# A change to a kernel

A Trainium2 kernel in raw Bass. Each change is traced through the code before it is run; then its result is given, and at the end why.

## The inputs

From the reference program:

~~~python
kernel_name = 'mk_gnn_resnorm_d1_gnn_r32_e8a216'
_drawn_inputs = setup_inputs
def setup_inputs(seed: int=0):
    np.random.seed(seed)
    _w = jnp.asarray
    def _rec_inputs():
        import jax
        import jax.numpy as jnp
        _gk = jax.random.key(seed)
        x = -0.0005121 + 1.001 * jax.random.normal(jax.random.fold_in(_gk, 1), (3125, 64), jnp.float32)
        _s = jax.random.randint(jax.random.fold_in(_gk, 2), (25000,), 0, 3125, jnp.int32)
        _d = jax.random.randint(jax.random.fold_in(_gk, 3), (25000,), 0, 3125, jnp.int32)
        _loop = jnp.arange(3125, dtype=jnp.int32)
        src = jnp.concatenate([_s, _d, _loop])
        dst = jnp.concatenate([_d, _s, _loop])
        _o = jnp.argsort(dst, stable=True)
        src = src[_o]
        dst = dst[_o]
        edge_weight1 = jax.random.uniform(jax.random.fold_in(_gk, 12), (53125, 1), jnp.float32, 0.0, 0.999999)
        return (x, src, dst, edge_weight1)
    x, src, dst, edge_weight1 = _rec_inputs()
    def _L0_gnn_setup():
        import jax, jax.numpy as jnp
        import numpy as np
        N_NODES = 50000
        N_EDGES = 25000
        NODE_NF = 64
        HIDDEN_NF = 128
        def _linear_params(key, fan_in, fan_out):
            kw, kb = jax.random.split(key)
            bound = 1.0 / np.sqrt(fan_in)
            W = jax.random.uniform(kw, (fan_in, fan_out), minval=-bound, maxval=bound, dtype=jnp.float32)
            b = jax.random.uniform(kb, (fan_out,), minval=-bound, maxval=bound, dtype=jnp.float32)
            return (W, b)
        key = jax.random.key(seed)
        ks = jax.random.split(key, 8)
        h = jax.random.normal(ks[0], (N_NODES, NODE_NF), dtype=jnp.float32)
        row = jax.random.randint(ks[1], (N_EDGES,), 0, N_NODES)
        col = jax.random.randint(ks[2], (N_EDGES,), 0, N_NODES)
        dist = jax.random.uniform(ks[3], (N_EDGES, 1), dtype=jnp.float32)
        eW1, eb1 = _linear_params(ks[4], 2 * NODE_NF + 1, HIDDEN_NF)
        eW2, eb2 = _linear_params(ks[5], HIDDEN_NF, HIDDEN_NF)
        nW1, nb1 = _linear_params(ks[6], HIDDEN_NF + NODE_NF, HIDDEN_NF)
        nW2, nb2 = _linear_params(ks[7], HIDDEN_NF, NODE_NF)
        return {'h': h, 'row': row, 'col': col, 'dist': dist, 'eW1': eW1, 'eb1': eb1, 'eW2': eW2, 'eb2': eb2, 'nW1': nW1, 'nb1': nb1, 'nW2': nW2, 'nb2': nb2}
    _L0_gnn_all = _L0_gnn_setup()
    _L0_gnn_in = {k: v for k, v in _L0_gnn_all.items() if k in ('eW1', 'eb1', 'eW2', 'eb2', 'nW1', 'nb1', 'nW2', 'nb2')}
    del _L0_gnn_all
    return {'x': x, 'src': src, 'dst': dst, 'edge_weight1': edge_weight1, 'L0_gnn_eW1': _L0_gnn_in['eW1'], 'L0_gnn_eb1': _L0_gnn_in['eb1'], 'L0_gnn_eW2': _L0_gnn_in['eW2'], 'L0_gnn_eb2': _L0_gnn_in['eb2'], 'L0_gnn_nW1': _L0_gnn_in['nW1'], 'L0_gnn_nb1': _L0_gnn_in['nb1'], 'L0_gnn_nW2': _L0_gnn_in['nW2'], 'L0_gnn_nb2': _L0_gnn_in['nb2']}
def setup_inputs(seed=0):
    import zlib
    import numpy as np
    out = dict(_drawn_inputs(seed))
    spreads = {}
    factors = {'edge_weight1': 39.441, 'L0_gnn_nb1': 4.257}
    for name, (base, spread) in spreads.items():
        noise = np.random.default_rng([zlib.crc32(name.encode()), seed]).standard_normal(out[name].shape)
        drawn = base * np.exp(spread * noise) if base else spread * noise
        out[name] = jnp.asarray(drawn.astype(out[name].dtype))
    for name, factor in factors.items():
        out[name] = (out[name] * factor).astype(out[name].dtype)
    return out
~~~

## The kernel

This version passes the check below. Parts that the changes do not touch are left out, as marked.

~~~python
from contextlib import ExitStack
import concourse.bass as bass
from concourse import mybir
F32 = mybir.dt.float32
BF16 = mybir.dt.bfloat16
I32 = mybir.dt.int32
ALU = mybir.AluOpType
ACT = mybir.ActivationFunctionType
AX = mybir.AxisListType
ENG = mybir.EngineType
NODES, NF, HID = 3125, 64, 128
EDGES = 53125
LO = 125
WIN = NODES // LO
EP = 125
ECOL = EDGES // EP
SLOT = 128
GT = 4
SPLITS = 3
EPS = 1e-5
ROUND = 1.5 * 2.0 ** 23
LOAD = [50, 30, 40, 42, 54, 52, 52, 52, 53]
CHUNKS = len(LOAD)
COL0 = [sum(LOAD[:k]) for k in range(CHUNKS)]
EVEN = [n + n % 2 for n in LOAD]
LEFT = WIN * (SLOT - 1)
def full_tiles(k):
    n = (EP * LOAD[k] + (LEFT if k else 0)) // SLOT
    return n + 1 - n % 2
FULL = [full_tiles(k) for k in range(CHUNKS)]
COLS = [n + WIN for n in FULL]
SURE = [-(-(EP * sum(LOAD[:k + 1]) - LEFT) // SLOT) for k in range(CHUNKS)]
FLUSH = EDGES // SLOT
TILES = FLUSH + WIN
GROUPS = TILES // GT
TABLE = 512
CMAX, NMAX, BATCH = max(COLS), max(EVEN), 6
V = 4
MERGED = 4
HALF = WIN // 2 + 1
WSPLIT = [(0, HALF), (HALF, WIN)]
RING = 6
HOT_RING = 5
SORTS = 3
TURNED = 3
ENC = 8192
TAG = 1 << 29
assert sum(LOAD) == ECOL and TILES % GT == 0 and all(n % 2 == 0 for n in LOAD[:-1]) and V * CMAX <= 512
assert all(EP * COL0[k] // SLOT + FULL[k] <= TABLE for k in range(CHUNKS)) and EP * max(LOAD) + SLOT <= 8000
def chunk_of(g):
    for k in range(CHUNKS):
        if GT * (g + 1) <= SURE[k]:
            return k
    return CHUNKS - 1
def batches(k):
    return [(a, min(BATCH, LOAD[k] - a)) for a in range(0, LOAD[k], BATCH)]
MATCH, SCAN, TOTAL, OFFSET, SUM, SLOTS, DEST, WINDOW, SORT, READ, CARRY, CLOSE, ENCODE, NODES_OF, NODE_X, RESIDUAL, CARRIED = (
    "match", "scan", "total", "offset", "sum", "slots", "dest", "window", "sort", "read", "carry", "close", "encode",
    "nodes_of", "node_x", "residual", "carried")
VECTOR, TENSOR = {}, {}
def at(table, step, *parts):
    table.setdefault(step, []).extend(parts)
def sorts(k, hots, steps):
    for i, (v, t) in enumerate(zip(hots, steps)):
        at(VECTOR, v, (SORT, k, i))
        at(TENSOR, t, (SORT, k, i))
        HOT_STEP.append(v)
    assert len(hots) == len(steps) == len(batches(k))
HOT_STEP = [-1] * len(batches(0))
# ... lines 70 to 131 left out
CODED = {0: (0, COL0[1]), 1: (COL0[1], COL0[2]), 2: (COL0[2], COL0[3]), 3: (COL0[3], ECOL)}
CODED_STEP = {5: 2, 12: 3}
CARRY_AT = {s + 1: k for s, parts in TENSOR.items() for name, k, i in parts if name == CARRY}
SORT_STEP = [-1] * len(batches(0)) + [s for s in sorted(TENSOR) for name, k, i in TENSOR[s] if name == SORT]
SIGNALLED = [n for n, s in enumerate(SORT_STEP) if s < 0 or n + SORTS < len(HOT_STEP) and HOT_STEP[n + SORTS] < s + 2]
BAT0 = [sum(len(batches(j)) for j in range(k)) for k in range(CHUNKS)]
FLUSH_GROUP = FLUSH // GT
TIGHT = FLUSH_GROUP - 4
SPANS = [(max(0, GT * n - FLUSH % GT), GT * n + GT - FLUSH % GT) for n in range(TILES // GT - FLUSH_GROUP)]
assert SPANS[-1][1] == WIN
PAIRS = [(b, min(b + 2, WIN)) for b in range(0, WIN, 2)]
PAIR_SPANS = [(a, min(a + 4, len(PAIRS))) for a in range(0, len(PAIRS), 4)]
PARTS = [(s, b, min(b + 4, WIN)) for s in range(1, SPLITS) for b in range(0, WIN, 4)]
USE_PQ = len(PAIR_SPANS)
USE_PARTS = USE_PQ + len(PAIRS)
USES = USE_PARTS + len(PARTS)
def part_use(s, b1):
    if s == 0:
        return USE_PQ + (b1 + 1) // 2 - 1
    return USE_PARTS + PARTS.index((s, (b1 - 1) // 4 * 4, b1))
OUT_SPANS = [(0, SPANS[1][1])] + SPANS[2:]
OUTS = len(OUT_SPANS)
LAST_SPLIT = [(0, 13), (13, 21), (21, WIN)]
ACT_SQUARES = (1, 3)
SUMMED = (2, 4, 1, 3, 5)
ROWS = [(0, 112), (112, LO)]
def build(nc, x, src, dst, edge_weight, eW1, eb1, eW2, eb2, nW1, nb1, nW2, nb2, out):
    with ExitStack() as ctx:
        def sb(name, shape, dt=F32):
            return ctx.enter_context(nc.sbuf_tensor(name, shape, dt))
        def ps(name, shape, dt=F32):
            return ctx.enter_context(nc.psum_tensor(name, shape, dt))
        def sem(name):
            return ctx.enter_context(nc.semaphore(name))
        q_table = nc.dram_tensor("q_table", [NODES, HID], F32).ap()
# ... lines 167 to 169 left out
        iota_f = sb("iota_f", [128, 512])
# ... lines 171 to 175 left out
        four_p = sb("four_p", [128, 1])
        ident_f = sb("ident_f", [128, 128])
        ident_b = sb("ident_b", [128, 128], BF16)
        minus_b = sb("minus_b", [128, 128], BF16)
        pick_b = sb("pick_b", [SPLITS, SPLITS * SPLITS], BF16)
        before = sb("before", [128, 128])
        ones = sb("ones", [128, 128])
        ones3 = sb("ones3", [SPLITS, 128], BF16)
        w1_sb = sb("w1_sb", [2 * NF, 2, 2, HID])
        eb1_sb = sb("eb1_sb", [HID, 1])
        w2_sb = sb("w2_sb", [HID, HID])
        bw_in = sb("bw_in", [1, 2, HID])
        bw_part = sb("bw_part", [SPLITS, 2, SPLITS, HID], BF16)
        b2_rows = sb("b2_rows", [SPLITS, GT, HID], BF16)
        n1x_sb = sb("n1x_sb", [2 * NF, 2, HID])
        n1a_sb = sb("n1a_sb", [HID, HID])
        nb1_sb = sb("nb1_sb", [HID, 1])
# ... lines 193 to 207 left out
        win_b = sb("win_b", [EP, ECOL + 1], BF16)
# ... lines 209 to 217 left out
        total, run_end, run_prev, rank, carried, summed, rounded, tiles, tiles_upto, base = (
            sb(name, [EP, WIN]) for name in (
                "total", "run_end", "run_prev", "rank", "carried", "summed", "rounded", "tiles", "tiles_upto", "base"))
# ... lines 221 to 258 left out
        turn_ps = ps("turn_ps", [128, 512])
# ... lines 260 to 267 left out
        def bank_of(k):
            return k % 2 if k else 1
        one_ps = [t[0:EP, 511:512] for t in flat_ps]
        pre_ps = [ps(f"pre_ps{i}", [128, 512]) for i in range(2)]
        e_ps = [ps(f"e_ps{i}", [128, 512]) for i in range(2)]
        seg_ps = ps("seg_ps", [128, 512])
        y_banks = [e_ps[1], turn_ps, pre_ps[0], e_ps[0], turn_ps, pre_ps[0]]
        hid_banks = [flat_ps[0], flat_ps[1]] * 3 + [flat_ps[0]]
        work_ps = [pre_ps[0], pre_ps[1], e_ps[0], e_ps[1]]
        names = ("src_in src_rest_in dst_in w_landed x_in w1_in b2_in_sem w2_in nodes_in iotas_ready fills_ready zeros_ready "
                 "v_done ident_ready consts_ready agg_clear work_ready work_read wc_in "
                 "b2_ps_ready b2_copied q_stored enc_ready load_ready "
                 "totals_ready offsets_ready dest_ready dests_ready upto_ready window_ready window_read rest_ready restT_ready "
                 "to_ready hots_ready sort_mm sorted_ready index_ready sort_read w_split w_full w_parted "
                 "hot_ready w_placed hotT_ps_ready hotT_ready hot32_ready step_ready pre_ready h1_ready e_ready e2_ready seg_ready "
                 "agg_added agg_whole hx_ps_ready hx_ready x_centred hid_ps_ready hid_summed hid_ready y_ready y_read ln_var ln_squared ln_squares ln_sd ln_done ln_inverse ln_first out_stored").split()
        (src_in, src_rest_in, dst_in, w_landed, x_in, w1_in, b2_in_sem, w2_in, nodes_in, iotas_ready, fills_ready, zeros_ready,
         v_done, ident_ready, consts_ready, agg_clear, work_ready, work_read, wc_in,
         b2_ps_ready, b2_copied, q_stored, enc_ready, load_ready,
         totals_ready, offsets_ready, dest_ready, dests_ready, upto_ready, window_ready, window_read, rest_ready, restT_ready,
         to_ready, hots_ready, sort_mm, sorted_ready, index_ready, sort_read, w_split, w_full, w_parted,
         hot_ready, w_placed, hotT_ps_ready, hotT_ready, hot32_ready, step_ready, pre_ready, h1_ready, e_ready, e2_ready, seg_ready,
         agg_added, agg_whole, hx_ps_ready, hx_ready, x_centred, hid_ps_ready, hid_summed, hid_ready, y_ready, y_read, ln_var, ln_squared, ln_squares, ln_sd, ln_done, ln_inverse, ln_first, out_stored) = (
            sem(n) for n in names)
        rows_in = [sem(f"rows_in{i}") for i in range(RING)]
        HOTS = [2 if k < MERGED else 1 + V for k in range(CHUNKS) for _ in batches(k)]
        FILLS = 7
        def first_done(m):
            return (step_ready, m + 1) if m <= TIGHT else (pre_ready, m - TIGHT)
        def second_done(m):
            return (step_ready, m + 3) if m < TIGHT - 1 else (e_ready, m - TIGHT + 2)
        def seg_done(m):
            return (step_ready, m + 5) if m < TIGHT - 3 else (seg_ready, m - TIGHT + 4)
        def turn_done(g):
            return (hotT_ps_ready, g + 1) if g < 2 else (step_ready, g - 1) if g - 2 <= TIGHT else (hotT_ps_ready, g - TIGHT)
        def table(t, t0, n, width):
            flat = t[:].rearrange("p t e -> p (t e)")
            at = slice(t0 * width, (t0 + n) * width) if isinstance(t0, int) else bass.ds(t0 * width, n * width)
            return flat[:, at].rearrange("p (t e) -> p t e", e=width)
        def windows_of(t, n):
            b0, b1 = SPANS[n]
            return t[:, 0:(b1 - b0) * LO].rearrange("p (b l) -> p b l", b=b1 - b0)
        block = ctx.enter_context(nc.Block())
        @block.sync
        def _(sp):
            def load_nodes(c0, c1, landed):
                for a, b in ROWS:
                    sp.dma_start(src_i[a:b, c0:c1], src.rearrange("(p t) -> p t", p=EP)[a:b, c0:c1]).then_inc(landed, 16)
            load_nodes(*CODED[0], src_in)
            for a, b in ROWS:
                sp.dma_start(w_in[a:b, :], edge_weight.rearrange("(p t) o -> p (t o)", p=EP)[a:b, :]).then_inc(w_landed, 16)
            for a, b in ROWS:
                sp.dma_start(dst_i[a:b, :], dst.rearrange("(p t) -> p t", p=EP)[a:b, :]).then_inc(dst_in, 16)
            load_nodes(COL0[1], ECOL, src_rest_in)
            sp.dma_start(eb1_sb[:], eb1.rearrange("(f a) -> f a", a=1)).then_inc(w2_in, 16)
            sp.dma_start(bw_in[:, 0, :], eb2.rearrange("(a f) -> a f", a=1)).then_inc(b2_in_sem, 16)
            sp.dma_start(bw_in[:, 1, :], eW1[2 * NF:2 * NF + 1, :]).then_inc(b2_in_sem, 16)
            sp.dma_start(w2_sb[:], eW2).then_inc(w2_in, 16)
            for e in range(2):
                sp.dma_start(n1x_sb[NF * e:NF * e + NF, e, :], nW1[0:NF, :]).then_inc(nodes_in, 16)
            sp.dma_start(n1a_sb[:], nW1[NF:NF + HID, :]).then_inc(nodes_in, 16)
            sp.dma_start(nb1_sb[:], nb1.rearrange("(f a) -> f a", a=1)).then_inc(nodes_in, 16)
            sp.dma_start(n2_sb[:], nW2).then_inc(nodes_in, 16)
            sp.dma_start(nb2_sb[:], nb2.rearrange("(a f) -> a f", a=1).to_broadcast([LO, NF])).then_inc(nodes_in, 16)
            q_rows_out = q_table.rearrange("(p b) f -> p b f", b=WIN)
            for n0, n1 in ((0, 7), (7, len(PAIRS))):
                sp.wait_ge(work_read, USE_PQ + n1)
                b0, b1 = PAIRS[n0][0], PAIRS[n1 - 1][1]
                for a, b in ROWS:
                    sp.dma_start(q_rows_out[a:b, b0:b1, :], q_sb[a:b, b0:b1, :]).then_inc(q_stored, 16)
            sp.wait_ge(b2_copied, SPLITS)
            sp.dma_start(p_table[LO:128].rearrange("p b s f -> p b (s f)"),
                         bw_part[:, 1].rearrange("p s f -> p (s f)").unsqueeze(1).to_broadcast([SPLITS, WIN, SPLITS * HID])) \
                .then_inc(wc_in, 16)
            for i, (b0, b1) in enumerate(LAST_SPLIT):
                sp.wait_ge(*((ln_done, i) if i else (ln_first, 1)))
                for a, b in ROWS:
                    sp.dma_start(out.rearrange("(p b) f -> p b f", b=WIN)[a:b, b0:b1, :],
                                 yc[a:b, b0:b1, :]).then_inc(out_stored, 16)
            sp.wait_ge(out_stored, 32 * len(LAST_SPLIT))
        @block.scalar
        def _(act):
            A = nc.scalar
            for a, b in ROWS:
                act.dma_start(x_sb[a:b, :], x.rearrange("(p b) f -> p (b f)", b=WIN)[a:b, :]).then_inc(x_in, 16)
            for e in range(2):
                act.dma_start(w1_sb[NF * e:NF * e + NF, :, e, :],
                              eW1[0:2 * NF, :].rearrange("(q p) f -> p q f", q=2)).then_inc(w1_in, 16)
            def clear(t):
                A.activation(t[:], ones[:, 0:1].to_broadcast([HID, NODES]), ACT.Copy, scale=0.0).then_inc(agg_clear, 1)
            act.wait_ge(fills_ready, 1)
            clear(agg[0])
            def twice(values):
                return values.unsqueeze(2).to_broadcast([EP, values.shape[1], 2])
            def high(t, a, b):
                return t[:, a:b].bitcast(BF16).rearrange("p (c e) -> p c e", e=2)[:, :, 1]
            def load_twice(v, a, b):
                t = w_in if v == 0 else enc_i[:, v - 1, :]
                A.activation(load[:, a:b, v, :], twice(high(t, a, b)), ACT.Copy).then_inc(load_ready, 1)
            def load_coded(k):
                act.wait_ge(enc_ready, k + 1)
                for v in range(1, V):
                    load_twice(v, *CODED[k])
# ... lines 371 to 389 left out
            def starts(k):
                return nc.values_load_multi_w_load_instructions(
                    queue_i[0:1, k:k + 1], engines=(ENG.Activation,), min_val=0, max_val=EP * COL0[k] // SLOT,
                    skip_runtime_bounds_check_because="no more full tiles than edges / 128")[1][0]
# ... lines 394 to 399 left out
            for q, (b0, b1) in enumerate(PAIRS):
                n = b1 - b0
                act.wait_ge(work_ready, USE_PQ + q + 1)
                both = work_ps[(USE_PQ + q) % 4][0:LO, 0:2 * n * HID].rearrange("p (q b f) -> p q b f", q=2, b=n)
                A.activation(p_table[0:LO, b0:b1, 0, :], both[:, 0], ACT.Copy)
                A.activation(q_sb[:, b0:b1, :], both[:, 1], ACT.Copy).then_inc(work_read, 1)
                if q == 2:
                    act.wait_ge(w_landed, 32)
                    load_twice(0, 0, ECOL)
                if q == 6:
                    load_coded(0)
            def copy_part(i):
                s, b0, b1 = PARTS[i]
                act.wait_ge(work_ready, USE_PARTS + i + 1)
                A.activation(p_table[0:LO, b0:b1, s, :],
                             work_ps[(USE_PARTS + i) % 4][0:LO, 0:(b1 - b0) * HID].rearrange("p (b f) -> p b f", b=b1 - b0),
                             ACT.Copy).then_inc(work_read, 1)
            for s in range(SPLITS):
                if s:
                    copy_part(s - 1)
                act.wait_ge(b2_ps_ready, s + 1)
                A.activation(bw_part[:, :, s, :], seg_ps[0:SPLITS, 0:2 * HID].rearrange("p (a f) -> p a f", a=2),
                             ACT.Copy).then_inc(b2_copied, 1)
            act.wait_ge(b2_ps_ready, SPLITS + 1)
            A.activation(b2_rows[:], seg_ps[0:SPLITS, 2 * HID:3 * HID].unsqueeze(1).to_broadcast([SPLITS, GT, HID]),
                         ACT.Copy).then_inc(b2_copied, 1)
            clear(agg[1])
            for i in range(2, len(PARTS)):
                copy_part(i)
                if i == 4:
                    split_weights(0)
                if i == 9:
                    load_coded(1)
            act.wait_ge(w2_in, 32)
            def place_weights(g):
                act.wait_ge(hot_ready, g + 1)
                if g == 0 or chunk_of(g) != chunk_of(g - 1):
                    act.wait_ge(w_parted, chunk_of(g) + 1)
                A.activation(hot[:, g % HOT_RING, :, LO:128], w_parts[:, GT * g:GT * g + GT, :], ACT.Copy).then_inc(w_placed, 1)
            def convert(g):
                if g >= 4:
                    act.wait_ge(*seg_done(g - 4))
                A.activation(hot32[:, g % 4], hot[:, g % HOT_RING, :, 0:LO], ACT.Copy).then_inc(hot32_ready, 1)
            def turned(g):
                act.wait_ge(*turn_done(g))
                if g >= TURNED:
                    act.wait_ge(*first_done(g - TURNED))
                if g in CARRY_AT:
                    A.activation(restT[:], restT_ps, ACT.Copy).then_inc(restT_ready, 1)
                A.activation(hotT[:, g % TURNED, :], hotT_ps, ACT.Copy).then_inc(hotT_ready, 1)
            def silu1(m):
                act.wait_ge(*first_done(m))
                if m >= 2:
                    act.wait_ge(*second_done(m - 2))
                A.activation(h1[:, m % 2, :], pre_ps[m % 2][:], ACT.Silu, bias=eb1_sb[:, 0:1]).then_inc(h1_ready, 1)
            def silu2(m):
                act.wait_ge(*second_done(m))
                if m >= 2:
                    act.wait_ge(*seg_done(m - 2))
                A.activation(e2[:, m % 2, :], e_ps[m % 2][:], ACT.Silu).then_inc(e2_ready, 1)
            def node_x(n):
                b0, b1 = SPANS[n]
                act.wait_ge(hx_ps_ready, n + 1)
                act.wait_ge(q_stored, 64)
                A.activation(hx[:, b0 * LO:b1 * LO], hid_banks[n][:, 0:(b1 - b0) * LO], ACT.Copy).then_inc(hx_ready, 1)
            def hidden(n):
                b0, b1 = SPANS[n]
                if n == 0:
                    act.wait_ge(nodes_in, 96)
                act.wait_ge(hid_summed, n + 1)
                if n >= 5:
                    act.wait_ge(y_ready, n - 4)
                A.activation(hT[:, n % 4, 0:(b1 - b0) * LO] if n else hT_first[:], hid_sb[:, n % 2, 0:(b1 - b0) * LO], ACT.Silu,
                             bias=nb1_sb[:, 0:1]).then_inc(hid_ready, 1)
            def first_squares():
                act.wait_ge(y_read, 1)
                for b in range(*OUT_SPANS[0]):
                    act.wait_ge(ln_var, b)
                    A.activation(square[:], yc[:, b, :], ACT.Square, accum_out=stat[:, 1, b:b + 1]).then_inc(ln_var, 1)
            def squares(i):
                b0, b1 = OUT_SPANS[i]
                act.wait_ge(y_read, i + 1)
                A.activation(squared[:, 1 + ACT_SQUARES.index(i), 0:b1 - b0, :], yc[:, b0:b1, :], ACT.Square).then_inc(ln_squared, 1)
            def deviation(i):
                b0, b1 = LAST_SPLIT[i]
                act.wait_ge(ln_var, OUT_SPANS[0][1])
                act.wait_ge(ln_squares, max(SUMMED.index(j) for j in SUMMED if OUT_SPANS[j][1] <= b1) + 1)
                A.activation(stat[:, 2, b0:b1], stat[:, 1, b0:b1], ACT.Sqrt, bias=eps_sb[:, 0:1],
                             scale=1.0 / NF).then_inc(ln_sd, 1)
            place_weights(0)
            turned(0)
            place_weights(1)
            turned(1)
            place_weights(2)
            for m in range(GROUPS):
# ... lines 495 to 509 left out
                if TIGHT < m < GROUPS - 3:
                    place_weights(m + 3)
                convert(m)
                if m in CODED_STEP:
                    load_coded(CODED_STEP[m])
                for name, n, i in TENSOR.get(m, ()):
                    if name == NODE_X:
# ... lines 517 to 527 left out
            hidden(6)
            act.wait_ge(fills_ready, FILLS)
            A.activation(root[:], eps_sb[:], ACT.Sqrt)
            squares(3)
# ... lines 532 to 535 left out
        def _(pool):
            P = nc.gpsimd
            P.iota(part_i[:], pattern=[[0, 1]], base=0, channel_multiplier=1).then_inc(iotas_ready, 1)
            P.iota(iota_i[:], pattern=[[1, 512]], base=0, channel_multiplier=0).then_inc(iotas_ready, 1)
            P.iota(dest_i[:], pattern=[[128, V], [1, WIN]], base=0, channel_multiplier=0).then_inc(iotas_ready, 1)
            fills = [(ones[:], 1.0), (ones3[:], 1.0), (run_prev[:], 0.0), (carried[:], 0.0), (win_b[:, ECOL:ECOL + 1], -1.0),
                     (queue_f[:], 0.0), (eps_sb[:], EPS)]
            zeros = [(w1_sb[NF:2 * NF, :, 0, :], 0.0), (w1_sb[0:NF, :, 1, :], 0.0), (xT[NF:2 * NF, len(PAIRS) - 1, :], 0.0),
                     (n1x_sb[NF:2 * NF, 0, :], 0.0), (n1x_sb[0:NF, 1, :], 0.0)]
            P.memset(fills[0][0], 1.0).then_inc(fills_ready, 1)
            pool.wait_ge(fills_ready, 1)
            for n, (t, value) in enumerate(zeros):
                pool.wait_ge(zeros_ready, n)
                P.memset(t, value).then_inc(zeros_ready, 1)
            pool.wait_ge(zeros_ready, len(zeros))
            for n, (t, value) in enumerate(fills):
                if n:
                    pool.wait_ge(fills_ready, n)
                    P.memset(t, value).then_inc(fills_ready, 1)
            pool.wait_ge(q_stored, 64)
            for g in range(GROUPS):
                if g == 0 or chunk_of(g) != chunk_of(g - 1):
# ... lines 558 to 570 left out
        def _(pe):
            def mm(o, lhsT, rhs, start, stop, **kw):
                return nc.tensor.matmul(o, lhsT, rhs, start=start, stop=stop, **kw)
            def sort(k, i):
                c, n = COLS[k], BAT0[k] + i
                a, m = batches(k)[i]
                if i == 0 and k:
                    pe.wait_ge(window_read, k + 1)
                pe.wait_ge(hots_ready, sum(HOTS[:n + 1]))
                for b in range(m):
                    last = mm(sort_ps[k % 2][:, :, 0:c], row_hot[:, n % SORTS, b, :], load_hot[:, n % SORTS, b, :, 0:c],
                              a + b == 0, k == 0 and a + b == LOAD[k] - 1)
                if n in SIGNALLED:
                    last.then_inc(sort_mm, 1)
# ... lines 585 to 627 left out
            def p_part(i):
                s, b0, b1 = PARTS[i]
                u = USE_PARTS + i
                o = work_ps[u % 4][0:LO, 0:(b1 - b0) * HID]
                pe.wait_ge(work_read, max(u - 4, part_use(s - 1, b1)) + 1)
                for b in range(b0, b1, 2):
                    n = min(2, b1 - b)
                    mm(o[:, (b - b0) * HID:(b - b0 + n) * HID], xT[0:n * NF, b // 2, :],
                       w1_sb[0:n * NF, 0, 0:n, :].rearrange("p b f -> p (b f)"), b == b0, False)
                for t in range(s):
                    last = mm(o, minus_b[0:LO, 0:LO], p_table[0:LO, b0:b1, t, :], False, t == s - 1)
                last.then_inc(work_ready, 1)
            parts = iter(range(len(PARTS)))
            def p_parts(n):
                for _ in range(n):
                    p_part(next(parts))
            pe.wait_ge(b2_in_sem, 32)
            for s in range(SPLITS):
                if s:
                    p_parts(1)
                    pe.wait_ge(b2_copied, s)
                last = mm(seg_ps[0:SPLITS, 0:2 * HID], ones[0:1, 0:SPLITS], bw_in[:].rearrange("p a f -> p (a f)"), True, s == 0)
                for t in range(s):
                    last = mm(seg_ps[0:SPLITS, 0:2 * HID], minus_b[0:SPLITS, 0:SPLITS], bw_part[:, :, t, :], False, t == s - 1)
                last.then_inc(b2_ps_ready, 1)
            sort(0, 0)
            pe.wait_ge(b2_copied, SPLITS)
            for s in range(SPLITS):
                last = mm(seg_ps[0:SPLITS, 2 * HID:3 * HID], pick_b[:, SPLITS * s:SPLITS * (s + 1)], bw_part[:, 0, s, :],
                          s == 0, s == SPLITS - 1)
            last.then_inc(b2_ps_ready, 1)
            for i in range(1, len(batches(0))):
                sort(0, i)
                if i in (1, 3, 5):
                    p_parts(1)
            def turn(g):
                pe.wait_ge(w_placed, g + 1)
                if g >= 1:
                    pe.wait_ge(hotT_ready, g)
                for j in range(GT):
                    last = nc.tensor.transpose(hotT_ps[:, j * 128:(j + 1) * 128], hot[:, g % HOT_RING, j, :], ident_b[:])
                if g in CARRY_AT:
                    pe.wait_ge(rest_ready, CARRY_AT[g])
                    last = nc.tensor.transpose(restT_ps, rest[:].rearrange("p v b -> p (v b)"), ident_b[:])
                return last
            p_flat = p_table[:].rearrange("p b s f -> p (b s f)")
            def first_layer(m):
# ... lines 675 to 679 left out
                pe.wait_ge(rows_in[m % RING], 16 * GT * (m // RING + 1))
                pe.wait_ge(hotT_ready, m + 1)
                if m >= 2:
                    pe.wait_ge(h1_ready, m - 1)
# ... lines 684 to 689 left out
                return last
            def second_layer(m):
                pe.wait_ge(h1_ready, m + 1)
                if m >= 2:
                    pe.wait_ge(e2_ready, m - 1)
                mm(e_ps[m % 2][:], ones3[:], b2_rows[:].rearrange("p j f -> p (j f)"), True, False)
                for j in range(GT):
                    last = mm(e_ps[m % 2][:, j * HID:(j + 1) * HID], h1[:, m % 2, j * 128:(j + 1) * 128], w2_sb[:],
                              False, j == GT - 1)
                return last
            def segment(m):
                pe.wait_ge(e2_ready, m + 1)
                pe.wait_ge(hot32_ready, m + 1)
                if m >= 1:
                    pe.wait_ge(agg_added, m * GT)
                for j in range(GT):
                    last = mm(seg_ps[:, j * LO:(j + 1) * LO], e2[:, m % 2, j * HID:(j + 1) * HID],
                              hot32[:, m % 4, j, :], True, True)
                return last
            def x_part(n):
                b0, b1 = SPANS[n]
                out = windows_of(hid_banks[n], n)
                firsts = [b0 + (b0 + e) % 2 for e in range(2) if b0 + (b0 + e) % 2 < b1]
                for first in firsts:
                    q0, q1 = first // 2, (b1 - 1 - first) // 2 + first // 2 + 1
                    last = mm(out[:, first - b0:b1 - b0:2, :], n1x_sb[:, first % 2, :], xT[:, q0:q1, :],
                              first == firsts[0], first == firsts[-1])
                return last
            def node_x(n):
                pe.wait_ge(w_parted, CHUNKS)
                pe.wait_ge(nodes_in, 96)
                pe.wait_ge(zeros_ready, 5)
                if n >= 2:
                    pe.wait_ge(hx_ready, n - 1)
                x_part(n).then_inc(hx_ps_ready, 1)
            def hidden(n):
                b0, b1 = SPANS[n]
                if n < 2:
                    pe.wait_ge(hx_ready, len(SPANS))
                else:
                    pe.wait_ge(hid_summed, n - 1)
                pe.wait_ge(agg_whole, n + 1)
                pe.wait_ge(agg_added, GT * (FLUSH_GROUP + n + 1))
                mm(hid_banks[n][:, 0:(b1 - b0) * LO], n1a_sb[:], agg[0][:, b0 * LO:b1 * LO], True, True) \
                    .then_inc(hid_ps_ready, 1)
            def node_out(i):
                b0, b1 = OUT_SPANS[i]
                n = i + 1
                pe.wait_ge(hid_ready, n + 1)
                if i == 0:
                    pe.wait_ge(x_centred, 1)
                if i >= 4:
                    pe.wait_ge(y_read, i - 2)
                for b in range(b0, b1):
                    at = b - SPANS[n][0]
# ... lines 745 to 757 left out
            p_parts(3)
            pe.wait_ge(work_read, USES)
            pe.wait_ge(wc_in, 16)
            pe.wait_ge(b2_copied, SPLITS + 1)
            pe.wait_ge(w2_in, 32)
            turn(0).then_inc(hotT_ps_ready, 1)
            turn(1).then_inc(hotT_ps_ready, 1)
            for m in range(GROUPS):
                first = first_layer(m)
# ... lines 767 to 785 left out
                    second_layer(m).then_inc(e_ready, 1)
                if m >= TIGHT:
                    segment(m - 1).then_inc(seg_ready, 1)
                if m == GROUPS - 1:
                    pe.wait_ge(y_read, 1)
                if m > TIGHT:
                    second_layer(m).then_inc(e_ready, 1)
                n = m - FLUSH_GROUP - 2
# ... lines 794 to 797 left out
                if m == GROUPS - 2:
                    node_out(0)
            segment(GROUPS - 1).then_inc(seg_ready, 1)
            hidden(5)
            node_out(1)
# ... lines 803 to 806 left out
        def _(dve):
            D = nc.vector
            steps = [0]
            def mark(ins):
                steps[0] += 1
                ins.then_inc(v_done, 1)
                return steps[0]
            def done(step):
                dve.wait_ge(v_done, step)
            def then(ins):
                done(mark(ins))
            dve.wait_ge(iotas_ready, 3)
            mark(D.tensor_copy(part_f[:], part_i[:]))
            then(D.tensor_copy(iota_f[:], iota_i[:]))
            D.tensor_scalar(ident_f[:], iota_f[:, 0:128], part_f[:, 0:1], None, ALU.is_equal).then_inc(ident_ready, 1)
            mark(D.tensor_scalar(before[:], iota_f[:, 0:128], part_f[:, 0:1], None, ALU.is_gt))
            mark(D.tensor_copy(iota0_b[:], iota_f[:, 0:128]))
# ... lines 824 to 826 left out
            mark(D.tensor_scalar(four_p[:], part_f[:], 4.0, None, ALU.mult))
            dve.wait_ge(ident_ready, 1)
            mark(D.tensor_copy(ident_b[:], ident_f[:]))
            then(D.tensor_scalar(minus_b[:], ident_f[:], -1.0, None, ALU.mult))
            D.tensor_scalar(pick_b[:], iota_f[0:SPLITS, 0:SPLITS * SPLITS], four_p[0:SPLITS, 0:1], None,
                            ALU.is_equal).then_inc(consts_ready, 1)
            def nodes(a, b):
                then(D.tensor_copy(node_f[:, a:b], src_i[:, a:b]))
                then(D.tensor_scalar(lo_t[:, a:b], node_f[:, a:b], 1.0 / WIN, -(WIN // 2) / WIN, ALU.mult, ALU.add))
                then(D.tensor_scalar(lo_f[:, a:b], lo_t[:, a:b], ROUND, -ROUND, ALU.add, ALU.add))
                then(D.scalar_tensor_tensor(win_b[:, a:b], lo_f[:, a:b], -float(WIN), node_f[:, a:b], ALU.mult, ALU.add))
            def encode(a, b):
                bits = w_in[:, a:b].bitcast(I32)
                mark(D.tensor_scalar(enc_t[:, 0, a:b], bits, 15, 16, ALU.bitwise_and, ALU.logical_shift_left))
                mark(D.tensor_scalar(enc_t[:, 1, a:b], lo_f[:, a:b], float(1 << 20), float(TAG + (1 << 20)), ALU.mult, ALU.add))
                then(D.tensor_scalar(enc_i[:, 1, a:b], bits, 12, 0x0FFF0000, ALU.logical_shift_left, ALU.bitwise_and))
                mark(D.tensor_scalar(enc_i[:, 0, a:b], dst_i[:, a:b], 16, TAG, ALU.logical_shift_left, ALU.bitwise_or))
                mark(D.tensor_scalar(enc_i[:, 1, a:b], enc_i[:, 1, a:b], TAG, None, ALU.bitwise_or))
                D.tensor_tensor(enc_i[:, 2, a:b], enc_t[:, 0, a:b], enc_t[:, 1, a:b], ALU.bitwise_or).then_inc(enc_ready, 1)
            added, picked, scanned = {}, {}, {}
            def part(name, k, i):
# ... lines 848 to 975 left out
            def queue(k):
                if k and k not in starts:
                    starts[k] = nc.values_load_multi_w_load_instructions(
                        queue_i[0:1, k:k + 1], engines=(ENG.DVE,), min_val=0, max_val=EP * COL0[k] // SLOT,
                        skip_runtime_bounds_check_because="no more full tiles than edges / 128")[1][0]
                return starts.get(k, 0)
            def pairs(ap):
                return ap.rearrange("p v (a b) -> p v a b", b=2)
            def sort(k, i):
                c, n = COLS[k], BAT0[k] + i
                a, m = batches(k)[i]
                q, c0 = n % SORTS, COL0[k] + a
                if n >= SORTS:
                    if n - SORTS in SIGNALLED:
                        dve.wait_ge(sort_mm, SIGNALLED.index(n - SORTS) + 1)
                    else:
                        dve.wait_ge(step_ready, SORT_STEP[n - SORTS] + 2)
                if i == 0:
                    dve.wait_ge(load_ready, 1 + (V - 1) * (min(k, 3) + 1))
                def iota(width):
                    return iota0_b[0:EP, 0:width].rearrange("p (a b) -> p a b", b=2).unsqueeze(1) \
                        .to_broadcast([EP, m, width // 2, 2])
                def each(t, width):
                    return t.unsqueeze(2).to_broadcast([EP, m, width // 2, 2])
                made = mark(D.tensor_tensor(pairs(col_hot[:, q, 0:m, 0:c]), iota(c), each(col2[:, a:a + m, :], c), ALU.is_equal))
                D.tensor_tensor(pairs(row_hot[:, q, 0:m, :]), iota(SLOT), each(row2[:, a:a + m, :], SLOT),
                                ALU.is_equal).then_inc(hots_ready, 1)
                done(made)
                if k < MERGED:
                    wide = [EP, m, V, c // 2, 2]
                    D.tensor_tensor(load_hot[:, q, 0:m, :, 0:c].rearrange("p m v (a b) -> p m v a b", b=2),
                                    pairs(col_hot[:, q, 0:m, 0:c]).unsqueeze(2).to_broadcast(wide),
                                    load[:, c0:c0 + m, :, :].unsqueeze(3).to_broadcast(wide), ALU.mult).then_inc(hots_ready, 1)
                    return
                for v in range(V):
                    D.tensor_tensor(pairs(load_hot[:, q, 0:m, v, 0:c]), pairs(col_hot[:, q, 0:m, 0:c]),
                                    each(load[:, c0:c0 + m, v, :], c), ALU.mult).then_inc(hots_ready, 1)
# ... lines 1013 to 1053 left out
            def one_hots(g):
                if g >= HOT_RING:
                    dve.wait_ge(*turn_done(g - HOT_RING))
                    dve.wait_ge(hot32_ready, g - HOT_RING + 1)
                D.tensor_tensor(pairs(hot[:, g % HOT_RING]),
                                iota1_b[:].rearrange("p (a b) -> p a b", b=2).unsqueeze(1).to_broadcast([128, GT, 64, 2]),
                                lo2[:, GT * g:GT * g + GT, :].unsqueeze(2).to_broadcast([128, GT, 64, 2]),
                                ALU.is_equal).then_inc(hot_ready, 1)
# ... lines 1062 to 1078 left out
            def merge(n):
                b0, b1 = SPANS[n]
                dve.wait_ge(agg_added, GT * (FLUSH_GROUP + 1))
                o = agg[0][:, b0 * LO:b1 * LO]
                D.tensor_tensor(o, o, agg[1][:, b0 * LO:b1 * LO], ALU.add).then_inc(agg_whole, 1)
            def add_x(n):
                b0, b1 = SPANS[n]
                if n < 2:
                    dve.wait_ge(hx_ready, len(SPANS))
                else:
                    dve.wait_ge(hid_ready, n - 1)
                dve.wait_ge(hid_ps_ready, n + 1)
                D.tensor_tensor(hid_sb[:, n % 2, 0:(b1 - b0) * LO], hid_banks[n][:, 0:(b1 - b0) * LO], hx[:, b0 * LO:b1 * LO],
                                ALU.add).then_inc(hid_summed, 1)
            def add_out(i):
                b0, b1 = OUT_SPANS[i]
                w = b1 - b0
                if i == 0:
                    dve.wait_ge(x_centred, 1)
                dve.wait_ge(y_ready, i + 1)
                D.tensor_tensor(yc[:, b0:b1, :], yc[:, b0:b1, :],
                                y_banks[i][0:LO, 0:w * NF].rearrange("p (b f) -> p b f", b=w), ALU.add).then_inc(y_read, 1)
            def squares(i):
                b0, b1 = OUT_SPANS[i]
                dve.wait_ge(y_read, i + 1)
                then(D.tensor_tensor(squared[:, 0, 0:b1 - b0, :], yc[:, b0:b1, :], yc[:, b0:b1, :], ALU.mult))
            def sum_squares(i):
                b0, b1 = OUT_SPANS[i]
                if i in ACT_SQUARES:
                    dve.wait_ge(ln_squared, ACT_SQUARES.index(i) + 1)
                at = squared[:, 1 + ACT_SQUARES.index(i) if i in ACT_SQUARES else 0, 0:b1 - b0, :]
                D.tensor_reduce(stat[:, 1, b0:b1], at, AX.X, ALU.add).then_inc(ln_squares, 1)
                dve.wait_ge(ln_squares, SUMMED.index(i) + 1)
            def inverse(i):
                b0, b1 = LAST_SPLIT[i]
                dve.wait_ge(ln_sd, i + 1)
                D.reciprocal(stat[:, 0, b0:b1], stat[:, 2, b0:b1]).then_inc(ln_inverse, 1)
            def scale(i):
                b0, b1 = LAST_SPLIT[i]
                dve.wait_ge(ln_inverse, i + 1)
                D.tensor_tensor(yc[:, b0:b1, :], yc[:, b0:b1, :],
                                stat[:, 0, b0:b1].unsqueeze(2).to_broadcast([LO, b1 - b0, NF]), ALU.mult).then_inc(ln_done, 1)
# ... lines 1121 to 1189 left out
_INS = ["x", "src", "dst", "edge_weight1", "L0_gnn_eW1", "L0_gnn_eb1", "L0_gnn_eW2", "L0_gnn_eb2",
        "L0_gnn_nW1", "L0_gnn_nb1", "L0_gnn_nW2", "L0_gnn_nb2"]
def kernel(**inputs):
# ... lines 1193 to 1198 left out
    for name in _INS:
        a = _np.ascontiguousarray(inputs[name])
        arrays[f"in_{name}_dram"] = a
        args.append(nc.dram_tensor(f"in_{name}_dram", a.shape, _mybir.dt.from_np(a.dtype), kind="ExternalInput").ap())
    args.append(nc.dram_tensor("out_0_dram", (NODES, NF), _mybir.dt.float32, kind="ExternalOutput").ap())
# ... lines 1204 to 1207 left out
~~~

## The check

Each version is built for the chip and then run in the instruction-level simulator with its race detector on. The run must end, and the outputs must be finite and agree with the reference within bounds. A version can fail by a data race, a semaphore race, a deadlock, NaN or inf, wrong values, a read of memory that it has not written, or a refusal by the build. The simulator fills memory that was never written with NaN and refuses most reads of bytes that still belong to an earlier tile.

## Change 1, to the kernel above

~~~diff
--- before.py
+++ after.py
@@ -177,16 +177,14 @@
         ident_f = sb("ident_f", [128, 128])
         ident_b = sb("ident_b", [128, 128], BF16)
         minus_b = sb("minus_b", [128, 128], BF16)
-        pick_b = sb("pick_b", [SPLITS, SPLITS * SPLITS], BF16)
         before = sb("before", [128, 128])
         ones = sb("ones", [128, 128])
-        ones3 = sb("ones3", [SPLITS, 128], BF16)
         w1_sb = sb("w1_sb", [2 * NF, 2, 2, HID])
         eb1_sb = sb("eb1_sb", [HID, 1])
         w2_sb = sb("w2_sb", [HID, HID])
-        bw_in = sb("bw_in", [1, 2, HID])
-        bw_part = sb("bw_part", [SPLITS, 2, SPLITS, HID], BF16)
-        b2_rows = sb("b2_rows", [SPLITS, GT, HID], BF16)
+        wc_row = sb("wc_row", [1, HID])
+        wc_part = sb("wc_part", [SPLITS, SPLITS, HID], BF16)
+        b2_sb = sb("b2_sb", [128, HID])
         n1x_sb = sb("n1x_sb", [2 * NF, 2, HID])
         n1a_sb = sb("n1a_sb", [HID, HID])
         nb1_sb = sb("nb1_sb", [HID, 1])
@@ -274,16 +272,16 @@
         y_banks = [e_ps[1], turn_ps, pre_ps[0], e_ps[0], turn_ps, pre_ps[0]]
         hid_banks = [flat_ps[0], flat_ps[1]] * 3 + [flat_ps[0]]
         work_ps = [pre_ps[0], pre_ps[1], e_ps[0], e_ps[1]]
-        names = ("src_in src_rest_in dst_in w_landed x_in w1_in b2_in_sem w2_in nodes_in iotas_ready fills_ready zeros_ready "
-                 "v_done ident_ready consts_ready agg_clear work_ready work_read wc_in "
-                 "b2_ps_ready b2_copied q_stored enc_ready load_ready "
+        names = ("src_in src_rest_in dst_in w_landed x_in w1_in wc_row_in w2_in nodes_in iotas_ready fills_ready zeros_ready "
+                 "v_done ident_ready consts_ready e_set b2_in bias_ready agg_clear work_ready work_read wc_in "
+                 "wc_ps_ready wc_copied q_stored enc_ready load_ready "
                  "totals_ready offsets_ready dest_ready dests_ready upto_ready window_ready window_read rest_ready restT_ready "
                  "to_ready hots_ready sort_mm sorted_ready index_ready sort_read w_split w_full w_parted "
                  "hot_ready w_placed hotT_ps_ready hotT_ready hot32_ready step_ready pre_ready h1_ready e_ready e2_ready seg_ready "
                  "agg_added agg_whole hx_ps_ready hx_ready x_centred hid_ps_ready hid_summed hid_ready y_ready y_read ln_var ln_squared ln_squares ln_sd ln_done ln_inverse ln_first out_stored").split()
-        (src_in, src_rest_in, dst_in, w_landed, x_in, w1_in, b2_in_sem, w2_in, nodes_in, iotas_ready, fills_ready, zeros_ready,
-         v_done, ident_ready, consts_ready, agg_clear, work_ready, work_read, wc_in,
-         b2_ps_ready, b2_copied, q_stored, enc_ready, load_ready,
+        (src_in, src_rest_in, dst_in, w_landed, x_in, w1_in, wc_row_in, w2_in, nodes_in, iotas_ready, fills_ready, zeros_ready,
+         v_done, ident_ready, consts_ready, e_set, b2_in, bias_ready, agg_clear, work_ready, work_read, wc_in,
+         wc_ps_ready, wc_copied, q_stored, enc_ready, load_ready,
          totals_ready, offsets_ready, dest_ready, dests_ready, upto_ready, window_ready, window_read, rest_ready, restT_ready,
          to_ready, hots_ready, sort_mm, sorted_ready, index_ready, sort_read, w_split, w_full, w_parted,
          hot_ready, w_placed, hotT_ps_ready, hotT_ready, hot32_ready, step_ready, pre_ready, h1_ready, e_ready, e2_ready, seg_ready,
@@ -291,7 +289,7 @@
             sem(n) for n in names)
         rows_in = [sem(f"rows_in{i}") for i in range(RING)]
         HOTS = [2 if k < MERGED else 1 + V for k in range(CHUNKS) for _ in batches(k)]
-        FILLS = 7
+        FILLS = 6
         def first_done(m):
             return (step_ready, m + 1) if m <= TIGHT else (pre_ready, m - TIGHT)
         def second_done(m):
@@ -320,9 +318,9 @@
                 sp.dma_start(dst_i[a:b, :], dst.rearrange("(p t) -> p t", p=EP)[a:b, :]).then_inc(dst_in, 16)
             load_nodes(COL0[1], ECOL, src_rest_in)
             sp.dma_start(eb1_sb[:], eb1.rearrange("(f a) -> f a", a=1)).then_inc(w2_in, 16)
-            sp.dma_start(bw_in[:, 0, :], eb2.rearrange("(a f) -> a f", a=1)).then_inc(b2_in_sem, 16)
-            sp.dma_start(bw_in[:, 1, :], eW1[2 * NF:2 * NF + 1, :]).then_inc(b2_in_sem, 16)
+            sp.dma_start(wc_row[:], eW1[2 * NF:2 * NF + 1, :]).then_inc(wc_row_in, 16)
             sp.dma_start(w2_sb[:], eW2).then_inc(w2_in, 16)
+            sp.dma_start(b2_sb[:], eb2.rearrange("(a f) -> a f", a=1).to_broadcast([128, HID])).then_inc(b2_in, 16)
             for e in range(2):
                 sp.dma_start(n1x_sb[NF * e:NF * e + NF, e, :], nW1[0:NF, :]).then_inc(nodes_in, 16)
             sp.dma_start(n1a_sb[:], nW1[NF:NF + HID, :]).then_inc(nodes_in, 16)
@@ -335,9 +333,9 @@
                 b0, b1 = PAIRS[n0][0], PAIRS[n1 - 1][1]
                 for a, b in ROWS:
                     sp.dma_start(q_rows_out[a:b, b0:b1, :], q_sb[a:b, b0:b1, :]).then_inc(q_stored, 16)
-            sp.wait_ge(b2_copied, SPLITS)
+            sp.wait_ge(wc_copied, SPLITS)
             sp.dma_start(p_table[LO:128].rearrange("p b s f -> p b (s f)"),
-                         bw_part[:, 1].rearrange("p s f -> p (s f)").unsqueeze(1).to_broadcast([SPLITS, WIN, SPLITS * HID])) \
+                         wc_part[:].rearrange("p s f -> p (s f)").unsqueeze(1).to_broadcast([SPLITS, WIN, SPLITS * HID])) \
                 .then_inc(wc_in, 16)
             for i, (b0, b1) in enumerate(LAST_SPLIT):
                 sp.wait_ge(*((ln_done, i) if i else (ln_first, 1)))
@@ -417,12 +415,8 @@
             for s in range(SPLITS):
                 if s:
                     copy_part(s - 1)
-                act.wait_ge(b2_ps_ready, s + 1)
-                A.activation(bw_part[:, :, s, :], seg_ps[0:SPLITS, 0:2 * HID].rearrange("p (a f) -> p a f", a=2),
-                             ACT.Copy).then_inc(b2_copied, 1)
-            act.wait_ge(b2_ps_ready, SPLITS + 1)
-            A.activation(b2_rows[:], seg_ps[0:SPLITS, 2 * HID:3 * HID].unsqueeze(1).to_broadcast([SPLITS, GT, HID]),
-                         ACT.Copy).then_inc(b2_copied, 1)
+                act.wait_ge(wc_ps_ready, s + 1)
+                A.activation(wc_part[:, s, :], seg_ps[0:SPLITS, 0:HID], ACT.Copy).then_inc(wc_copied, 1)
             clear(agg[1])
             for i in range(2, len(PARTS)):
                 copy_part(i)
@@ -486,6 +480,13 @@
                 act.wait_ge(ln_squares, max(SUMMED.index(j) for j in SUMMED if OUT_SPANS[j][1] <= b1) + 1)
                 A.activation(stat[:, 2, b0:b1], stat[:, 1, b0:b1], ACT.Sqrt, bias=eps_sb[:, 0:1],
                              scale=1.0 / NF).then_inc(ln_sd, 1)
+            def put_bias(m):
+                A.activation(e_ps[m % 2][:].rearrange("p (j f) -> p j f", j=GT), b2_sb[:].unsqueeze(1).to_broadcast([128, GT, HID]),
+                             ACT.Copy).then_inc(bias_ready, 1)
+            act.wait_ge(b2_in, 16)
+            act.wait_ge(e_set, 1)
+            put_bias(0)
+            put_bias(1)
             place_weights(0)
             turned(0)
             place_weights(1)
@@ -510,6 +511,12 @@
                 if TIGHT < m < GROUPS - 3:
                     place_weights(m + 3)
                 convert(m)
+                if 2 <= m <= TIGHT:
+                    act.wait_ge(e2_ready, m - 1)
+                    put_bias(m - 2)
+                if m == TIGHT or TIGHT < m < GROUPS - 1:
+                    act.wait_ge(e2_ready, m)
+                    put_bias(m - 1)
                 if m in CODED_STEP:
                     load_coded(CODED_STEP[m])
                 for name, n, i in TENSOR.get(m, ()):
@@ -538,7 +545,7 @@
             P.iota(part_i[:], pattern=[[0, 1]], base=0, channel_multiplier=1).then_inc(iotas_ready, 1)
             P.iota(iota_i[:], pattern=[[1, 512]], base=0, channel_multiplier=0).then_inc(iotas_ready, 1)
             P.iota(dest_i[:], pattern=[[128, V], [1, WIN]], base=0, channel_multiplier=0).then_inc(iotas_ready, 1)
-            fills = [(ones[:], 1.0), (ones3[:], 1.0), (run_prev[:], 0.0), (carried[:], 0.0), (win_b[:, ECOL:ECOL + 1], -1.0),
+            fills = [(ones[:], 1.0), (run_prev[:], 0.0), (carried[:], 0.0), (win_b[:, ECOL:ECOL + 1], -1.0),
                      (queue_f[:], 0.0), (eps_sb[:], EPS)]
             zeros = [(w1_sb[NF:2 * NF, :, 0, :], 0.0), (w1_sb[0:NF, :, 1, :], 0.0), (xT[NF:2 * NF, len(PAIRS) - 1, :], 0.0),
                      (n1x_sb[NF:2 * NF, 0, :], 0.0), (n1x_sb[0:NF, 1, :], 0.0)]
@@ -641,21 +648,16 @@
             def p_parts(n):
                 for _ in range(n):
                     p_part(next(parts))
-            pe.wait_ge(b2_in_sem, 32)
+            pe.wait_ge(wc_row_in, 16)
             for s in range(SPLITS):
                 if s:
                     p_parts(1)
-                    pe.wait_ge(b2_copied, s)
-                last = mm(seg_ps[0:SPLITS, 0:2 * HID], ones[0:1, 0:SPLITS], bw_in[:].rearrange("p a f -> p (a f)"), True, s == 0)
+                    pe.wait_ge(wc_copied, s)
+                last = mm(seg_ps[0:SPLITS, 0:HID], ones[0:1, 0:SPLITS], wc_row[:], True, s == 0)
                 for t in range(s):
-                    last = mm(seg_ps[0:SPLITS, 0:2 * HID], minus_b[0:SPLITS, 0:SPLITS], bw_part[:, :, t, :], False, t == s - 1)
-                last.then_inc(b2_ps_ready, 1)
+                    last = mm(seg_ps[0:SPLITS, 0:HID], minus_b[0:SPLITS, 0:SPLITS], wc_part[:, t, :], False, t == s - 1)
+                last.then_inc(wc_ps_ready, 1)
             sort(0, 0)
-            pe.wait_ge(b2_copied, SPLITS)
-            for s in range(SPLITS):
-                last = mm(seg_ps[0:SPLITS, 2 * HID:3 * HID], pick_b[:, SPLITS * s:SPLITS * (s + 1)], bw_part[:, 0, s, :],
-                          s == 0, s == SPLITS - 1)
-            last.then_inc(b2_ps_ready, 1)
             for i in range(1, len(batches(0))):
                 sort(0, i)
                 if i in (1, 3, 5):
@@ -690,12 +692,10 @@
                 return last
             def second_layer(m):
                 pe.wait_ge(h1_ready, m + 1)
-                if m >= 2:
-                    pe.wait_ge(e2_ready, m - 1)
-                mm(e_ps[m % 2][:], ones3[:], b2_rows[:].rearrange("p j f -> p (j f)"), True, False)
+                pe.wait_ge(bias_ready, m + 1)
                 for j in range(GT):
                     last = mm(e_ps[m % 2][:, j * HID:(j + 1) * HID], h1[:, m % 2, j * 128:(j + 1) * 128], w2_sb[:],
-                              False, j == GT - 1)
+                              False, True, skip_group_check=True)
                 return last
             def segment(m):
                 pe.wait_ge(e2_ready, m + 1)
@@ -758,8 +758,10 @@
             p_parts(3)
             pe.wait_ge(work_read, USES)
             pe.wait_ge(wc_in, 16)
-            pe.wait_ge(b2_copied, SPLITS + 1)
             pe.wait_ge(w2_in, 32)
+            for t in e_ps:
+                last = mm(t[:], ident_b[:], ident_b[:].unsqueeze(1).to_broadcast([128, GT, 128]), True, True)
+            last.then_inc(e_set, 1)
             turn(0).then_inc(hotT_ps_ready, 1)
             turn(1).then_inc(hotT_ps_ready, 1)
             for m in range(GROUPS):
@@ -827,9 +829,8 @@
             mark(D.tensor_scalar(four_p[:], part_f[:], 4.0, None, ALU.mult))
             dve.wait_ge(ident_ready, 1)
             mark(D.tensor_copy(ident_b[:], ident_f[:]))
-            then(D.tensor_scalar(minus_b[:], ident_f[:], -1.0, None, ALU.mult))
-            D.tensor_scalar(pick_b[:], iota_f[0:SPLITS, 0:SPLITS * SPLITS], four_p[0:SPLITS, 0:1], None,
-                            ALU.is_equal).then_inc(consts_ready, 1)
+            done(steps[0])
+            D.tensor_scalar(minus_b[:], ident_f[:], -1.0, None, ALU.mult).then_inc(consts_ready, 1)
             def nodes(a, b):
                 then(D.tensor_copy(node_f[:, a:b], src_i[:, a:b]))
                 then(D.tensor_scalar(lo_t[:, a:b], node_f[:, a:b], 1.0 / WIN, -(WIN // 2) / WIN, ALU.mult, ALU.add))
~~~

### Trace

1. The diff, hunk by hunk.
 - Buffers: `pick_b`, `ones3`, `bw_in`, `bw_part`, `b2_rows` go; `wc_row` [1,128], `wc_part` [3,3,128] bf16 and `b2_sb` [128,128] fp32 come.
 - Semaphores: `b2_in_sem`, `b2_ps_ready`, `b2_copied` become `wc_row_in`, `wc_ps_ready`, `wc_copied`; `e_set`, `b2_in`, `bias_ready` are new. `FILLS` goes from 7 to 6.
 - Sync: one DMA into `wc_row`, one broadcast DMA into `b2_sb`; the `p_table[LO:128]` DMA reads `wc_part`.
 - Scalar: the split copies lose the bias half; `put_bias` writes `e_ps[m % 2]`, twice before the loop and then inside it.
 - GpSimd: the `ones3` fill goes.
 - Tensor: the split uses 128 columns of `seg_ps`; `second_layer` drops the opening bias matmul and the `e2_ready` wait, waits for `bias_ready`, and accumulates; two identity matmuls set up both `e_ps` banks.
 - Vector: `pick_b` goes; `minus_b` now increments `consts_ready`.

2. The edge-weight row. `wc_row` is written by one DMA with increment 16, and `pe.wait_ge(wc_row_in, 16)` covers it. For s = 0 the matmul opens with start True and stop `s == 0`; for s = 1 the group is the row followed by one subtraction of `wc_part[:, 0, :]`, after `wc_copied >= 1`. At s = 2 two subtractions follow, after `wc_copied >= 2`. ScalarE writes `wc_part[:, s, :]` after `wc_ps_ready >= s + 1`. The Sync DMA waits for `wc_copied >= 3`. The source flattens to 3 × 384 and is broadcast to 3 × 25 × 384, the destination's shape. Every producer is waited on.

3. The constants. The list `fills` now has ones, run_prev, carried, win_b, queue_f, eps: six entries, equal to `FILLS = 6`. `act.wait_ge(fills_ready, 1)` still means `ones`. On Vector, `done(steps[0])` waits for `ident_b`, and `minus_b` then signals `consts_ready`, as the last constant. Nothing printed still names `pick_b` or `ones3`.

4. Are the PSUM bits set for a ScalarE seed? The Trainium skill's PSUM page says ScalarE writes neither set nor clear the written-bits, and that a matmul without the first flag adds where the bit is set. The new `mm(t[:], ident_b[:], ident_b[:].unsqueeze(1)...)` runs with start True over 128 partitions and 512 columns of each `e_ps` bank, so all bits there become set. It comes after `pe.wait_ge(work_read, USES)`, so the last work reads are finished. `put_bias(0)` follows `e_set`, incremented by the second matmul; matmuls complete in program order. The bias is fp32 into PSUM, a legal ScalarE write. `b2_sb` is covered by `b2_in >= 16`.

5. Counting `bias_ready`. FLUSH = 53125 // 128 = 415, TILES = 440, GROUPS = 110, FLUSH_GROUP = 103, TIGHT = 99. After the two early calls the count is 2, serving groups 0 and 1. At m = 2, `put_bias(0)` seeds bank 0 for group 2 and the count is 3, matching `m + 1` in `second_layer(2)`. At m = 50 the count becomes 51, for group 50. At m = 99 `put_bias(97)` seeds group 99 (count 100) and `put_bias(98)` seeds group 100 (count 101). From m = 100 on, `put_bias(m - 1)` seeds group m + 1 with count m + 2. At m = 108 that is `put_bias(107)`, bank 1, group 109, count 110. The last needed value, `109 + 1`, is reached exactly.

6. Can the ScalarE waits block? At step m up to TIGHT the wait is `e2_ready >= m - 1`, met by `silu2(m - 2)`; its own wait is `step_ready >= m + 1`, the same value as `silu1(m)`. After TIGHT the wait `e2_ready >= m` needs `silu2(m - 1)`, which `segment(m - 1)` on TensorE also needs in step m. The lines placing `silu2` before `convert` are left out, so this stays unproven, but the numbers fit. The removed `e2_ready` wait in `second_layer` is carried by `bias_ready`, since each put follows the `silu2` that emptied its bank.

7. Who else writes the `e_ps` banks between a put and its use? `y_banks = [e_ps[1], turn_ps, pre_ps[0], e_ps[0], ...]`, so output 0 lives in `e_ps[1]`. `add_out(0)` reads `y_banks[0]`, and `if m == GROUPS - 2: node_out(0)` runs at the end of TensorE step 108. The write in `node_out` is partly left out, but the reading side fixes its bank. Then at m = 109 comes `pe.wait_ge(y_read, 1)` followed by `second_layer(109)` in `e_ps[1]`. In the old code that call opened with a start True bias matmul after the wait, so the bank could hold output 0 meanwhile. The new code puts group 109's bias there at ScalarE step 108.

8. Is `put_bias(107)` ordered against `node_out(0)` and its reader? The put waits only for `e2_ready >= 108`, that is `silu2(107)`. `node_out(0)` follows `segment(107)`, which waits for `e2_ready >= 108`, and `second_layer(108)`, which waits for `bias_ready >= 109`, the put of step 107. Its printed own waits are `hid_ready >= 2` and `x_centred >= 1`. The nearest hot-tile wait, `hot32_ready >= 109` for `segment(108)`, comes in step 109, later. Nothing on the put's side waits for `y_ready` or `y_read`.

9. Could `hid_ready >= 2` order the put first? `n = m - FLUSH_GROUP - 2` suggests TensorE's `hidden(1)` at step 106 and `hidden(3)` at step 108. ScalarE's `hidden(1)` is in left-out lines; if it sits at step 106 or 107 it precedes the put and orders nothing. Then ScalarE's write of `e_ps[1]` and TensorE's write of the same bank are unordered, as is the Vector read in `add_out(0)`. If it sits after the put at step 108, the order is fixed with the put first.

10. In that fixed order, what does group 109 accumulate on? `node_out(0)` overwrites bank 1, and `second_layer(109)` has no start flag, so in output 0's partitions the four matmuls add onto output 0's numbers, or overwrite a cleared bit, never onto the bias there. `silu2(109)` then reads there a sum without eb2 and the last four tiles' messages are wrong. No placement gives the right values except a put after `y_read`, which no printed wait arranges.

11. The other reused bank: `e_ps[0]` is output 3. Its last put is at m = 107 for group 108, consumed at TensorE step 108. With no put at m = 109 (`m < GROUPS - 1`), bank 0 has no such overlap.

12. Weighing. The split, the counts and the bits hold. The last put into `e_ps[1]` meets `node_out(0)` there with no printed wait between them. The forecast is a data race on that PSUM bank; the lesser alternative, if `hid_ready` happens to order the put first, is wrong values from a lost bias.

Verdict before the run: it fails with a data race (chance of passing: 5 in 100).

### Result

The version failed with a data race.

~~~text
PsumBankConflict: PSUM bank conflict (core 0): PE WRITE(e_ps1) and the earlier Activation WRITE(e_ps1) both use PSUM bank 6, partitions 0-31, and nothing orders them: the earlier instruction is Activation instruction #777 and engine PE is only synchronized with Activation instructions through #775.
Prior Instruction I-2094 : ACT Activation wait:S[e2_ready]>=108 out=[dt.float32@e_ps1_set:[[512, 128], [1, 512]]] in=[dt.float32@b2_sb_set:[[128, 128], [0, 4], [1, 128]], 0, 1, 0] func=ActivationFunctionType.Copy  update:S[bias_ready]++1
Current Instruction I-16507 :  PE Matmult wait:S[x_centred]>=1 out=[dt.float32@e_ps1_set:[[512, 125], [1, 64]]] in=[dt.float32@n2_sb_set:[[64, 128], [1, 64]], dt.float32@hT_first_set:[[125, 128], [1, 125]]] start_tensor_calc=True stop_tensor_calc=True tile_size=(128, 128) tile_position=(0, 0) 
~~~

## Trying a fix

Steps 7 and 8 name it: Activation #777, waiting `e2_ready>=108`, is `put_bias(107)`, while PE, in `node_out(0)`, is synchronized only through #775. A repair must put after `y_read`, and first set bits again: `node_out(0)` starts groups covering only 320 columns. `silu2(109)` already depends on `y_read`.

~~~diff
--- before.py
+++ after.py
@@ -448,4 +448,7 @@
                 A.activation(h1[:, m % 2, :], pre_ps[m % 2][:], ACT.Silu, bias=eb1_sb[:, 0:1]).then_inc(h1_ready, 1)
             def silu2(m):
+                if m == GROUPS - 1:
+                    act.wait_ge(e_set, 2)
+                    put_bias(m)
                 act.wait_ge(*second_done(m))
                 if m >= 2:
@@ -515,5 +518,5 @@
                     act.wait_ge(e2_ready, m - 1)
                     put_bias(m - 2)
-                if m == TIGHT or TIGHT < m < GROUPS - 1:
+                if TIGHT <= m < GROUPS - 2:
                     act.wait_ge(e2_ready, m)
                     put_bias(m - 1)
@@ -791,4 +794,6 @@
                 if m == GROUPS - 1:
                     pe.wait_ge(y_read, 1)
+                    mm(e_ps[m % 2][:], ident_b[:], ident_b[:].unsqueeze(1).to_broadcast([128, GT, 128]), True, True) \
+                        .then_inc(e_set, 1)
                 if m > TIGHT:
                     second_layer(m).then_inc(e_ready, 1)
~~~

The last put now follows `node_out(0)`, its Vector read and a full-bank matmul that sets every bit. Puts 0 to 108 come as before, and the put inside `silu2(109)` makes `bias_ready` 110. That call already depended on `second_layer(109)` and so on `y_read`, so no new cycle is expected. The remaining risks are a conflict in left-out lines that this one hid, and whether ordering through `e_set` carries the Vector read. Chance of passing: 87 in 100.

The patched version passed the check.

The run confirms that the new order ends with right values; the patched version was not run on a chip. The patch cures the conflict. It gives up the early seed of group 109 and adds a matmul to set bits. The try's "A repair must put after `y_read`" holds only while group 109 keeps a ScalarE seed in `e_ps[1]`, the bank of output 0. No run tested the moved put without that matmul, so its need is not proven by a run; that `node_out(0)` covers only 320 columns partly rests on left-out lines. `e_ps[0]`, output 3, needs no mending, since its last put serves group 108.

## Why change 1 failed

The rule comes from the PSUM page of the Trainium skill: two engines in one bank and quadrant need ordering, and a seed counts only where the written-bits are set. Before the change, `pe.wait_ge(y_read, 1)` sat before TensorE's `second_layer(109)`. That was enough while the bias was a TensorE matmul with its own start flag, but it does not hold back ScalarE.

A chip can be harmed: simultaneous access raises `PSUM_COLLISION`, and even without overlap in time, a seed that lands before the Vector read destroys output 0, and an output that lands after the seed overwrites it in the columns of the output and clears the bits of the whole bank.

The trace in hindsight. The forecast was right. Step 7 found the shared bank and step 8 the missing order. The result settles the doubt of step 9, which rested on left-out lines: `hid_ready` did not order the put.

Step 10's "No placement gives the right values except a put after `y_read`" leaves out the bits that it mentions itself. The start flags of `node_out(0)` clear the bank's bits, and five windows of 64 columns set at most 320 of 512 again, if the left-out lines write no more. The patched version therefore sets them all before the put. For the same reason step 12's claim that the bits hold is true of groups 0 to 108 only: for group 109 the bits set in step 4 are cleared by `node_out(0)`. Step 6 rested on left-out lines for the place of `silu2`; the first run reached the conflict at the tail without a reported deadlock, and the patched version ran to its end. The counts of step 5 stand, except that the patched version makes the last put, for group 109, inside `silu2(109)`.

To carry over. When a PSUM bank's opening write moves from TensorE to another engine, check every other tenant of that bank again: waits placed on TensorE's queue do not by themselves guard the new writer, and a tenant's start flag clears the bits that the seed relies on.
